# A change to a kernel

A Trainium2 kernel in Tile for eight cores. Each change is traced through the code before it is run; then its result is given, and at the end why.

## The inputs

From the reference program:

~~~python
kernel_name = 'mk_conv_preact_d2_conv_nchw64_r2_4a0ae2'
~~~

The reference program's inputs, by name, type and shape, before any split over the cores:

~~~text
x: bfloat16 [16, 32, 112, 112]
L1_conv_gn1_w: bfloat16 [32]
L1_conv_gn1_b: bfloat16 [32]
L1_conv_conv1_w: bfloat16 [32, 33, 3, 3]
L1_conv_conv1_b: bfloat16 [32]
L1_conv_gn2_w: bfloat16 [32]
L1_conv_gn2_b: bfloat16 [32]
L1_conv_conv2_w: bfloat16 [32, 33, 3, 3]
L1_conv_conv2_b: bfloat16 [32]
L1_conv_gn3_w: bfloat16 [32]
L1_conv_gn3_b: bfloat16 [32]
~~~

## The kernel

This version passes the check below.

~~~python
import numpy as np
import ml_dtypes
from concourse import mybir
import concourse.bass as bass
from concourse.replica_groups import get_dma_mask_from_physical
from concourse.libnrt import logical_to_physical_core_id, PhysicalAddress
F32 = mybir.dt.float32
BF = mybir.dt.bfloat16
ALU = mybir.AluOpType
AF = mybir.ActivationFunctionType
EPS = 1e-5
STEPS = 6
DT = 1.0 / STEPS
ACT_BANKS = (0, 1, 2)
DVE_BANKS = (3, 4, 5, 6)
NPIX = 112 * 112
EB = 8
def input_shard_spec():
    return {"x": (("core_a", "core_b", "hbm"), None, None, None)}
def _consts():
    n = 112
    k = np.arange(n)[:, None].astype(np.float64)
    m = np.arange(n)[None, :].astype(np.float64)
    d = np.cos(np.pi * (2.0 * m + 1.0) * k / (2.0 * n))
    s = np.full((n, 1), np.sqrt(2.0 / n))
    s[0, 0] = np.sqrt(1.0 / n)
    dct_t = (s * d).T
    ch = np.arange(128) % 32
    same = (ch[:, None] == ch[None, :]).astype(np.float32)
    g = np.concatenate([0.25 * same, same / (n * n), 0.25 * same * len(DVE_BANKS) / 7], axis=1).astype(np.float32)
    rep = (np.arange(32)[:, None] == ch[None, :]).astype(np.float32)
    sel = np.zeros((9, 3, 128), np.float32)
    for v in range(3):
        for t in (0, 1, 2):
            sel[3 * t, v, 0] = 1.0
            sel[3 * t + 2, v, 1] = 1.0
        if v == 1:
            sel[0:3, v, 2] = 1.0
            sel[0, v, 3] = -1.0
            sel[2, v, 4] = -1.0
        if v == 2:
            sel[6:9, v, 5] = 1.0
            sel[6, v, 6] = -1.0
            sel[8, v, 7] = -1.0
    ind = np.zeros((8, 6, 120), np.float32)
    for st in range(6):
        t = -st / STEPS
        ind[0, st, 0:8:2] = t
        ind[1, st, 1:8:2] = t
        e = ind[:, st, 8:]
        e[2, :] = t
        e[5, :] = t
        for r in (0, 3, 6):
            e[r, 0] = t
        for r in (1, 4, 7):
            e[r, 111] = t
    bf = ml_dtypes.bfloat16
    return dct_t.astype(bf), g, same.astype(bf), rep.astype(bf), sel.reshape(9, 384).astype(bf), ind.reshape(8, 720).astype(bf)
def kernel(tc, ins, outs):
    nc = tc.nc
    x, out = ins["x"], outs[0]
    PE, V, S, G = nc.tensor, nc.vector, nc.scalar, nc.gpsimd
    c_dct, c_g, c_same, c_rep, c_sel, c_ind = _consts()
    land = nc.dram_tensor("land", [16, 32, 112, 112], BF)
    with tc.sbuf_pool(name="sb", bufs=1) as sb, \
            tc.sbuf_pool(name="sm", bufs=4) as sm, \
            tc.psum_pool(name="psa", bufs=3) as psa, \
            tc.psum_pool(name="psb", bufs=3) as psb, \
            tc.psum_pool(name="pqa", bufs=1) as pqa, \
            tc.psum_pool(name="pqb", bufs=1) as pqb:
        ps, pq = (psa, psb), (pqa, pqb)
        d_dct = nc.inline_tensor(c_dct, name="c_dct")
        d_g = nc.inline_tensor(c_g, name="c_g")
        d_same = nc.inline_tensor(c_same, name="c_same")
        d_rep = nc.inline_tensor(c_rep, name="c_rep")
        d_sel = nc.inline_tensor(c_sel, name="c_sel")
        d_ind = nc.inline_tensor(c_ind, name="c_ind")
        dct = sb.tile([112, 112], BF, name="dct")
        gm = sb.tile([128, 384], F32, name="gm")
        same = sb.tile([128, 128], BF, name="same")
        rep = sb.tile([32, 128], BF, name="rep")
        sel = sb.tile([9, 3, 128], BF, name="sel")
        ind = sb.tile([128, 6, 120], BF, name="ind")
        wraw = [sb.tile([32, 33, 9], BF, name="wraw%d" % i) for i in range(2)]
        par = sb.tile([32, 6], BF, name="par")
        xh = [sb.tile([112, 32, 112], BF, name="xh%d" % i) for i in range(2)]
        xc = [sb.tile([128, 28, 112], BF, name="xc%d" % i) for i in range(2)]
        epst = sb.tile([128, 1], F32, name="epst")
        V.memset(epst[:], EPS)
        zero = sb.tile([128, 1], F32, name="zero")
        V.memset(zero[:], 0.0)
        warm = sb.tile([128, 1], F32, name="warm")
        S.activation(warm[:], epst[:], AF.Sqrt, bias=zero[:])
        G.memset(ind[:], 0.0)
        def load_x(i):
            nc.sync.dma_start(out=xh[i][:], in_=x[i].rearrange("c h w -> h c w"))
            for p in range(4):
                nc.sync.dma_start(out=xc[i][32 * p:32 * p + 32],
                                  in_=x[i].rearrange("c (i p) w -> p c i w", p=4)[p])
        nc.sync.dma_start(out=dct[:], in_=d_dct[:, :])
        load_x(0)
        nc.sync.dma_start(out=gm[:], in_=d_g[:, :])
        nc.sync.dma_start(out=same[:], in_=d_same[:, :])
        nc.sync.dma_start(out=rep[:], in_=d_rep[:, :])
        for j in range(2):
            nc.sync.dma_start(out=wraw[j][:].rearrange("o i t -> o (i t)"),
                              in_=ins["L1_conv_conv%d_w" % (j + 1)][:, :, :, :].rearrange("o i a b -> o (i a b)"))
        for j in range(3):
            nc.gpsimd.dma_start(out=par[:, 2 * j:2 * j + 1],
                                in_=ins["L1_conv_gn%d_w" % (j + 1)][:].rearrange("(c o) -> c o", o=1))
            nc.gpsimd.dma_start(out=par[:, 2 * j + 1:2 * j + 2],
                                in_=ins["L1_conv_gn%d_b" % (j + 1)][:].rearrange("(c o) -> c o", o=1))
        load_x(1)
        nc.sync.dma_start(out=sel[:].rearrange("a b c -> a (b c)"), in_=d_sel[:, :])
        nc.sync.dma_start(out=ind[0:8].rearrange("a b c -> a (b c)"), in_=d_ind[:, :])
        wb, wcor = [], []
        pp = sb.tile([128, 6], F32, name="pp")
        aw = sb.tile([128, 2], F32, name="aw")
        nbw = sb.tile([128, 2], F32, name="nbw")
        sg = sb.tile([128, 2], F32, name="sg")
        up = sb.tile([128, 4], F32, name="up")
        bk = sb.tile([128, 6, 2], F32, name="bk")
        def prep_weights():
            pv = pq[0].tile([128, 512], F32, name="pq")
            PE.matmul(pv[:, 0:6], lhsT=rep[:], rhs=par[:], start=True, stop=True)
            V.tensor_copy(pp[:], pv[:, 0:6])
            V.tensor_scalar(sg[:], pp[:, 0:4:2], 0.0, 2.0, op0=ALU.is_ge, op1=ALU.mult)
            V.tensor_scalar(sg[:], sg[:], -1.0, None, op0=ALU.add)
            V.tensor_tensor(aw[:], pp[:, 0:4:2], sg[:], op=ALU.mult)
            V.tensor_scalar(aw[:], aw[:], 1e-18, None, op0=ALU.max)
            V.reciprocal(nbw[:], aw[:])
            V.scalar_tensor_tensor(nbw[:], in0=nbw[:], scalar=-1.0, in1=pp[:, 1:4:2], op0=ALU.mult, op1=ALU.mult)
            V.tensor_scalar(up[:, 0:2], pp[:, 4:6], DT, None, op0=ALU.mult)
            V.tensor_scalar(up[:, 2:4], up[:, 0:2], sg[:, 0:1], None, op0=ALU.mult)
            V.memset(bk[:, 0], 0.0)
            for k in range(1, 6):
                V.tensor_scalar(bk[:, k, 0:1], up[:, 3:4], float(k), None, op0=ALU.mult)
                V.tensor_scalar(bk[:, k, 1:2], up[:, 3:4], 2.0 * k, None, op0=ALU.mult)
            idn = sb.tile([32, 32], BF, name="idn")
            V.tensor_scalar(idn[:], rep[:, 0:32], sg[0:32, 1:2], None, op0=ALU.mult)
            for j in range(2):
                ident = idn[:] if j == 0 else rep[:, 0:32]
                wp = sb.tile([32, 3, 5, 32], BF, name="wp%d" % j)
                G.memset(wp[:], 0.0)
                for dx in range(3):
                    G.tensor_copy(wp[:, dx, 1:4], wraw[j][:, 1:33, dx:9:3].rearrange("o i k -> o k i"))
                pw = pq[0].tile([128, 512], F32, name="pq")
                for dx in range(3):
                    for jj in range(2):
                        PE.matmul(pw[:, (dx * 2 + jj) * 32:(dx * 2 + jj) * 32 + 32],
                                  lhsT=wp[:, dx, 1 - jj:5 - jj, :], rhs=ident, start=True, stop=True)
                w = sb.tile([128, 3 + j, 3, 64], BF, name="wb%d" % j)
                wv = w[:].rearrange("p v a b -> p v (a b)")
                V.tensor_copy(wv[:, 0], pw[:, 0:192])
                V.tensor_copy(wv[0:64, 1], pw[64:128, 0:192])
                V.tensor_copy(wv[64:128, 1], pw[0:64, 0:192])
                if j == 0:
                    V.tensor_copy(wv[:, 2], wv[:, 1])
                    V.memset(w[0:32, 2, :, 0:32], 0.0)
                    V.memset(w[96:128, 2, :, 32:64], 0.0)
                else:
                    V.tensor_copy(wv[:, 2], wv[:, 0])
                    V.memset(w[0:32, 2, :, 0:32], 0.0)
                    V.tensor_copy(wv[:, 3], wv[:, 1])
                    V.memset(w[32:64, 3, :, 32:64], 0.0)
                wb.append(w)
                pt0 = pq[0].tile([128, 512], F32, name="pq")
                PE.matmul(pt0[0:9, 0:32], lhsT=wraw[j][:, 0, :], rhs=ident, start=True, stop=True)
                w0t = sb.tile([9, 32], BF, name="w0t%d" % j)
                V.tensor_copy(w0t[:], pt0[0:9, 0:32])
                pc = pq[0].tile([128, 512], F32, name="pq")
                for v in range(3):
                    PE.matmul(pc[:, 32 * v:32 * v + 32], lhsT=sel[:, v, :], rhs=w0t[:], start=True, stop=True)
                cs = []
                combos = ((0, 0), (2, 1)) if j == 0 else ((0, 0), (1, 0), (0, 2))
                for ci, (a, b) in enumerate(combos):
                    cw = sb.tile([128, 64], BF, name="cw%d%d" % (j, ci))
                    V.tensor_copy(cw[:, 0:32], pc[:, 32 * a:32 * a + 32])
                    V.tensor_copy(cw[:, 32:64], pc[:, 32 * b:32 * b + 32])
                    cs.append(cw)
                wcor.append(cs)
        def flat(ap):
            return ap.rearrange("p a b -> p (a b)")
        def stat_tail(im, tag, st, sa=None, px=None):
            tag += "ab"[im]
            pt = pq[im].tile([128, 512], F32, name="pq") if px is None else px
            pm = pt[:, 448:450]
            opened = px is not None
            def acc(col, n, lhs, rhs, stop):
                nonlocal opened
                for h in (0, 64):
                    PE.matmul(pm[h:h + 64, col:col + n], lhsT=lhs[:, h:h + 64], rhs=rhs, start=not opened, stop=stop,
                              skip_group_check=True)
                opened = True
            if sa is not None:
                n = len(ACT_BANKS)
                acc(0, 2, gm[:, 128:256], sa[:, n - 1:n + 1], False)
                for k in range(n - 1):
                    acc(0, 1, gm[:, 128:256], sa[:, k:k + 1], False)
            with tc.high_priority():
                mv = sm.tile([128, 2], F32, name="mv" + tag)
                V.bn_aggr(mv[:], st[:].rearrange("p a b -> p (a b)"))
                V.scalar_tensor_tensor(mv[:, 1:2], in0=mv[:, 0:1], scalar=mv[:, 0:1], in1=mv[:, 1:2],
                                       op0=ALU.mult, op1=ALU.add)
                acc(0, 2, gm[:, 0:128] if sa is None else gm[:, 256:384], mv[:], True)
                var = sm.tile([128, 4], F32, name="va" + tag)
                V.tensor_copy(var[:, 3:4], pm[:, 0:1])
                m = var[:, 3:4]
                V.scalar_tensor_tensor(var[:, 0:1], in0=m, scalar=m, in1=pm[:, 1:2],
                                       op0=ALU.mult, op1=ALU.subtract, reverse1=True)
                S.activation(var[:, 1:2], var[:, 0:1], AF.Sqrt, bias=epst[:, 0:1])
                V.reciprocal(var[:, 2:3], var[:, 1:2])
            return m, var
        def threshold(im, tag, sd, k, m):
            tau = sm.tile([128, 2], F32, name="tau" + tag + "ab"[im])
            V.scalar_tensor_tensor(tau[:, 0:1], in0=sd, scalar=nbw[:, k:k + 1], in1=m, op0=ALU.mult, op1=ALU.add)
            return tau
        def scale_weights(im, j, r):
            V.tensor_scalar(ws[im][j][:].rearrange("p v a b -> p (v a b)"), wb[j][:].rearrange("p v a b -> p (v a b)"),
                            r, aw[:, j:j + 1], op0=ALU.mult, op1=ALU.mult)
        yb = [sb.tile([128, 28, 112], BF, name="y%d" % i) for i in range(2)]
        x1b = [sb.tile([128, 28, 112], BF, name="x1%d" % i) for i in range(2)]
        hx = [sb.tile([128, 28, 112], BF, name="hx%d" % i) for i in range(2)]
        pb = [sb.tile([128, 28, 112], BF, name="pb%d" % i) for i in range(2)]
        tb = [sb.tile([128, 28, 112], BF, name="tb%d" % i) for i in range(2)]
        Sn = [[sb.tile([128, 28, 116], BF, name="s%d%d" % (i, k)) for k in range(2)] for i in range(2)]
        Tn = [[sb.tile([128, 28, 116], BF, name="t%d%d" % (i, k)) for k in range(2)] for i in range(2)]
        ws = [[sb.tile([128, 3 + j, 3, 64], BF, name="ws%d%d" % (i, j)) for j in range(2)] for i in range(2)]
        for i in range(2):
            for k in range(2):
                G.memset(Sn[i][k][:, :, 0:2], 0.0)
                G.memset(Sn[i][k][:, :, 114:116], 0.0)
        def norm(src, tau, dst, b0, b1, eng):
            d = dst[:, b0:b1, 2:114]
            if eng == "act":
                S.activation(d, src[:, b0:b1], AF.Relu, bias=tau[:, 1:2])
                return
            V.tensor_scalar(d, src[:, b0:b1], tau[:, 0:1], tau[:, 0:1], op0=ALU.max, op1=ALU.subtract)
        def dma(o, i):
            nc.sync.dma_start(out=o, in_=i)
        def early_y(im):
            s, t = Sn[im][0], Tn[im][0]
            G.tensor_copy(t[64:128, 0:1], s[64:128, 27:28])
            for b0, b1 in ((0, 4), (4, EB)):
                G.tensor_copy(t[0:64, b0:b1], s[0:64, b0:b1])
                a = max(b0, 1)
                G.tensor_copy(t[64:128, a:b1], s[64:128, a - 1:b1 - 1])
        def early_h(im):
            s, t = Sn[im][1], Tn[im][1]
            for b0, b1 in ((0, 4), (4, EB)):
                G.tensor_copy(t[64:128, b0:b1], s[64:128, b0:b1])
                G.tensor_copy(t[0:64, b0:b1], s[0:64, b0 + 1:b1 + 1])
        def late_y(im, b0, b1):
            s, t = Sn[im][0], Tn[im][0]
            dma(t[0:64, b0:b1], s[0:64, b0:b1])
            dma(t[64:128, b0:b1], s[64:128, b0 - 1:b1 - 1])
        def late_h(im, b0, b1):
            s, t = Sn[im][1], Tn[im][1]
            dma(t[64:128, b0:b1], s[64:128, b0:b1])
            e = min(b1, 27)
            dma(t[0:64, b0:e], s[0:64, b0 + 1:e + 1])
            if b1 == 28:
                dma(t[0:64, 27:28], s[0:64, 0:1])
        def conv(im, ci, step, st, sa, px=None):
            s, t = Sn[im][ci], Tn[im][ci]
            w = ws[im][ci]
            src = ((t, 1), (s, 0)) if ci == 0 else ((s, 0), (t, 1))
            corr = step > 0
            iN = ind[:, step, 0:8].rearrange("p (a b) -> p a b", b=2)
            iE = ind[:, step, 8:120]
            h = hx[im]
            for b in range(7):
                pt = ps[im].tile([128, 4, 112], F32, name="pt")
                ops = [[], []]
                for hf in range(2):
                    o = pt[64 * hf:64 * hf + 64]
                    seam = None
                    if hf == 0 and b == 0:
                        seam, wv, cv = 0, 2, wcor[ci][1]
                    elif ci == 1 and hf == 1 and b == 6:
                        seam, wv, cv = 3, 3, wcor[ci][2]
                    tl, wn = src[hf]
                    if seam is None:
                        r0, r1 = 0, 4
                    else:
                        r0, r1 = (1, 4) if seam == 0 else (0, 3)
                        for dx in range(3):
                            ops[hf].append((o[:, seam], w[:, wv, dx], tl[:, 4 * b + seam, dx + 1:dx + 113]))
                        if corr:
                            ops[hf].append((o[:, seam], cv[:], iE))
                    for dx in range(3):
                        ops[hf].append((o[:, r0:r1], w[:, wn, dx], tl[:, 4 * b + r0:4 * b + r1, dx + 1:dx + 113]))
                    if corr:
                        ops[hf].append((o[:, r0:r1, 0:112:111], wcor[ci][0][:], iN[:, r0:r1]))
                for q in range(max(len(ops[0]), len(ops[1]))):
                    for hf in range(2):
                        if q < len(ops[hf]):
                            oo, l, r = ops[hf][q]
                            PE.matmul(oo, lhsT=l, rhs=r, start=q == 0, stop=q == len(ops[hf]) - 1,
                                      skip_group_check=True)
                hb = h[:, 4 * b:4 * b + 4]
                if b in ACT_BANKS:
                    k = ACT_BANKS.index(b)
                    S.activation(hb, pt[:], AF.Copy, accum_out=sa[:, k:k + 1])
                    if b == ACT_BANKS[-1]:
                        S.activation(tb[im][:, 0:4 * b + 4], h[:, 0:4 * b + 4], AF.Square,
                                     accum_out=sa[:, k + 1:k + 2])
                else:
                    S.activation(hb, pt[:], AF.Copy)
                    V.bn_stats(st[:, b - DVE_BANKS[0]], flat(hb))
                if px is not None:
                    pr = pb[im][:, 4 * b:4 * b + 4]
                    G.tensor_tensor(pr, yb[im][:, 4 * b:4 * b + 4], hb, op=ALU.mult)
                    for h0 in (0, 64):
                        PE.matmul(px[h0:h0 + 64, 0:448], lhsT=same[:, h0:h0 + 64], rhs=flat(pr), start=b == 0, stop=b == 6,
                                  skip_group_check=True)
        def image(im):
            X = "ab"[im]
            st = sm.tile([128, 7, 6], F32, name="st" + X)
            for b in range(7):
                V.bn_stats(st[:, b], flat(xc[im][:, 4 * b:4 * b + 4]))
            o1 = sb.tile([112, 112, 32], BF, name="o1" + X)
            for g in range(8):
                pt = ps[im].tile([128, 4, 112], F32, name="pt")
                for c in range(4):
                    PE.matmul(pt[0:112, c], lhsT=xh[im][:, 4 * g + c, :], rhs=dct[:],
                              start=True, stop=True, skip_group_check=True)
                S.activation(o1[:, :, 4 * g:4 * g + 4].rearrange("p k c -> p c k"), pt[0:112], AF.Copy)
            m, vs = stat_tail(im, "x", st)
            yield "dct1"
            x1 = x1b[im]
            st = sm.tile([128, 7, 6], F32, name="st" + X)
            for b in range(7):
                pt = ps[im].tile([128, 4, 112], F32, name="pt")
                for k in range(4):
                    i = 4 * b + k
                    PE.matmul(pt[:, k], lhsT=o1[:, 4 * i:4 * i + 4, :], rhs=dct[:],
                              start=True, stop=True, skip_group_check=True)
                if b == 0:
                    V.memset(pt[0:32, 0, 0:1], 0.0)
                xb = flat(x1[:, 4 * b:4 * b + 4])
                V.scalar_tensor_tensor(xb, in0=flat(pt[:]), scalar=vs[:, 2:3],
                                       in1=flat(xc[im][:, 4 * b:4 * b + 4]), op0=ALU.mult, op1=ALU.add)
                V.bn_stats(st[:, b], xb)
            yield "dct2"
            m, vs = stat_tail(im, "y", st)
            v0 = sm.tile([128, 4], F32, name="v0" + X)
            V.tensor_tensor(v0[:, 0:1], vs[:, 2:3], sg[:, 0:1], op=ALU.mult)
            V.scalar_tensor_tensor(v0[:, 1:2], in0=m, scalar=-1.0, in1=v0[:, 0:1], op0=ALU.mult, op1=ALU.mult)
            y = yb[im]
            for b0, b1 in ((14, 28), (0, 14)):
                V.tensor_scalar(y[:, b0:b1], x1[:, b0:b1], v0[:, 0:1], v0[:, 1:2], op0=ALU.mult, op1=ALU.add)
            V.scalar_tensor_tensor(v0[:, 2:3], in0=vs[:, 0:1], scalar=vs[:, 2:3], in1=vs[:, 2:3],
                                   op0=ALU.mult, op1=ALU.mult)
            sd = sm.tile([128, 2], F32, name="sd" + X)
            S.activation(sd[:, 0:1], v0[:, 2:3], AF.Sqrt, bias=epst[:, 0:1])
            m = zero[:]
            vy = v0[:, 2:3]
            yield "y0"
            for step in range(STEPS):
                last = step == STEPS - 1
                with tc.high_priority():
                    V.reciprocal(sd[:, 1:2], sd[:, 0:1])
                    tau = threshold(im, "u", sd[:, 0:1], 0, m)
                    scale_weights(im, 0, sd[:, 1:2])
                    norm(y, tau, Sn[im][0], 27, 28, "dve")
                    norm(y, tau, Sn[im][0], 0, EB, "dve")
                    early_y(im)
                    for b0, b1 in ((EB, 16), (16, 27)):
                        norm(y, tau, Sn[im][0], b0, b1, "dve")
                        late_y(im, b0, b1 if b1 < 27 else 28)
                if last:
                    V.tensor_scalar(tb[im][:], y[:], sg[:, 0:1], None, op0=ALU.mult)
                    G.tensor_tensor(y[:], tb[im][:], x1[:], op=ALU.add)
                yield "norm1"
                st = sm.tile([128, len(DVE_BANKS), 6], F32, name="sv" + X)
                sa = sm.tile([128, 8], F32, name="sa" + X)
                conv(im, 0, step, st, sa)
                yield "conv1"
                m, vs = stat_tail(im, "c", st, sa)
                with tc.high_priority():
                    tau = threshold(im, "c", vs[:, 1:2], 1, m)
                    norm(hx[im], tau, Sn[im][1], 0, EB + 1, "dve")
                    scale_weights(im, 1, vs[:, 2:3])
                    early_h(im)
                    norm(hx[im], tau, Sn[im][1], EB + 1, 17, "dve")
                    late_h(im, EB, 16)
                    norm(hx[im], tau, Sn[im][1], 17, 28, "dve")
                    late_h(im, 16, 28)
                yield "norm2"
                st = sm.tile([128, len(DVE_BANKS), 6], F32, name="sv" + X)
                sa = sm.tile([128, 8], F32, name="sa" + X)
                px = None if last else pq[im].tile([128, 512], F32, name="pq")
                conv(im, 1, step, st, sa, px)
                yield "conv2"
                m, vs = stat_tail(im, "d", st, sa, px)
                u = 0 if last else 2
                sc = sm.tile([128, 2], F32, name="sc" + X)
                V.tensor_tensor(sc[:, 0:1], vs[:, 2:3], up[:, u:u + 1], op=ALU.mult)
                V.scalar_tensor_tensor(sc[:, 1:2], in0=m, scalar=sc[:, 0:1], in1=up[:, u + 1:u + 2],
                                       op0=ALU.mult, op1=ALU.subtract, reverse1=True)
                if not last:
                    sx = sm.tile([128, 4], F32, name="sx" + X)
                    S.activation(flat(pb[im][:, 0:4]), px[:, 0:448], AF.Copy, scale=2.0 / NPIX, accum_out=sx[:, 0:1])
                    V.scalar_tensor_tensor(sx[:, 1:2], in0=m, scalar=bk[:, step, 1:2], in1=sx[:, 0:1],
                                           op0=ALU.mult, op1=ALU.subtract, reverse1=True)
                    V.scalar_tensor_tensor(sx[:, 2:3], in0=vs[:, 0:1], scalar=sc[:, 0:1], in1=sx[:, 1:2],
                                           op0=ALU.mult, op1=ALU.add)
                    V.scalar_tensor_tensor(sx[:, 3:4], in0=sx[:, 2:3], scalar=sc[:, 0:1], in1=vy,
                                           op0=ALU.mult, op1=ALU.add)
                    vy = sx[:, 3:4]
                    sd = sm.tile([128, 2], F32, name="sd" + X)
                    S.activation(sd[:, 0:1], vy, AF.Sqrt, bias=epst[:, 0:1])
                t = tb[im]
                for ck, (b0, b1) in enumerate(((14, 28), (0, 14))):
                    V.tensor_scalar(t[:, b0:b1], hx[im][:, b0:b1], sc[:, 0:1], sc[:, 1:2], op0=ALU.mult, op1=ALU.add)
                    V.tensor_tensor(y[:, b0:b1], y[:, b0:b1], t[:, b0:b1], op=ALU.add)
                m = bk[:, step + 1, 0:1] if not last else None
                yield "end"
        prep_weights()
        a, b = image(0), image(1)
        for _ in range(5):
            next(a)
        pend = [b, a]
        while pend:
            for g in list(pend):
                if next(g, None) is None:
                    pend.remove(g)
        with tc.collective(replica_groups=[list(range(8))], shared_outs=[land[:]], sems=8) as cc:
            for arm in tc.SwitchCoreId([mybir.EngineType.Pool, mybir.EngineType.SP]):
                rank = arm.logical % 8
                tgt = logical_to_physical_core_id(arm.logical - rank, arm.node_id_4)
                pa = PhysicalAddress.from_phys(tgt, node_id=arm.node_id_4)
                if rank == 0:
                    cc.wait_entry_barrier(synchronizes=[land[:]])
                    for s in range(2):
                        for p in range(4):
                            nc.sync.dma_start(out=out[s].rearrange("c (i p) w -> p c i w", p=4)[p],
                                              in_=yb[s][32 * p:32 * p + 32])
                    for r in range(1, 8):
                        src = logical_to_physical_core_id(arm.logical + r, arm.node_id_4)
                        n = bin(get_dma_mask_from_physical(src, tgt)).count("1")
                        cc.wait_inc(cc.sems[r], 2 * n, acquire=[land[2 * r:2 * r + 2]])
                        nc.sync.dma_start(out=out[2 * r:2 * r + 2].rearrange("b c h w -> (b c) (h w)"),
                                          in_=land[2 * r:2 * r + 2].rearrange("b c h w -> (b c) (h w)"))
                else:
                    m = get_dma_mask_from_physical(int(arm) % 128, tgt)
                    bits = [i for i in range(16) if m >> i & 1]
                    n = len(bits) // 4
                    for s in range(2):
                        cc.remote_dma_fused([bass.RemoteDMATransfer(
                            dma_engine_mask=sum(1 << q for q in bits[n * p:n * p + n]),
                            srcs=[yb[s][32 * p:32 * p + 32].rearrange("c i w -> c (i w)")],
                            dsts=[bass.Dst(land[2 * rank + s].rearrange("c (i p) w -> p c i w", p=4)[p],
                                           rid=pa.rid, pnc=pa.pnc, write_sem=cc.sems[rank].sem)],
                            alu_op=bass.HOSTGEN_ALU_COPY) for p in range(4)])
~~~

## The check

Each version is built for the chip and then run in the instruction-level simulator with its race detector on. The run must end, and the outputs must be finite and agree with the reference within bounds. A version can fail by a data race, a semaphore race, a deadlock, NaN or inf, wrong values, a read of memory that it has not written, or a refusal by the build. The simulator fills memory that was never written with NaN and refuses most reads of bytes that still belong to an earlier tile. Tile gives a tile its slot at its first write; tiles of one tag take their slots in the order in which the code first writes them, while other ready work may be reordered; a deadlock over slots is found when the kernel is built.

## Change 1, to the kernel above

~~~diff
--- before.py
+++ after.py
@@ -11,8 +11,10 @@
 EPS = 1e-5
 STEPS = 6
 DT = 1.0 / STEPS
-ACT_BANKS = (0, 1, 2)
-DVE_BANKS = (3, 4, 5, 6)
+ORDER = ((1, 2, 3, 4, 5, 6, 0), (0, 1, 2, 3, 4, 5, 6))
+N_ACT = 3
+N_DVE = 7 - N_ACT
+DVE_PROD = (2, 4)
 NPIX = 112 * 112
 EB = 8
 def input_shard_spec():
@@ -27,7 +29,7 @@
     dct_t = (s * d).T
     ch = np.arange(128) % 32
     same = (ch[:, None] == ch[None, :]).astype(np.float32)
-    g = np.concatenate([0.25 * same, same / (n * n), 0.25 * same * len(DVE_BANKS) / 7], axis=1).astype(np.float32)
+    g = np.concatenate([0.25 * same, same / (n * n), 0.25 * same * N_DVE / 7], axis=1).astype(np.float32)
     rep = (np.arange(32)[:, None] == ch[None, :]).astype(np.float32)
     sel = np.zeros((9, 3, 128), np.float32)
     for v in range(3):
@@ -193,7 +195,7 @@
                               skip_group_check=True)
                 opened = True
             if sa is not None:
-                n = len(ACT_BANKS)
+                n = N_ACT
                 acc(0, 2, gm[:, 128:256], sa[:, n - 1:n + 1], False)
                 for k in range(n - 1):
                     acc(0, 1, gm[:, 128:256], sa[:, k:k + 1], False)
@@ -212,12 +214,14 @@
                 V.reciprocal(var[:, 2:3], var[:, 1:2])
             return m, var
         def threshold(im, tag, sd, k, m):
-            tau = sm.tile([128, 2], F32, name="tau" + tag + "ab"[im])
+            tau = sm.tile([128, 1], F32, name="tau" + tag + "ab"[im])
             V.scalar_tensor_tensor(tau[:, 0:1], in0=sd, scalar=nbw[:, k:k + 1], in1=m, op0=ALU.mult, op1=ALU.add)
             return tau
         def scale_weights(im, j, r):
-            V.tensor_scalar(ws[im][j][:].rearrange("p v a b -> p (v a b)"), wb[j][:].rearrange("p v a b -> p (v a b)"),
-                            r, aw[:, j:j + 1], op0=ALU.mult, op1=ALU.mult)
+            q = sm.tile([128, 1], F32, name="q%d" % j + "ab"[im])
+            V.tensor_tensor(q[:], r, aw[:, j:j + 1], op=ALU.mult)
+            S.activation(ws[im][j][:].rearrange("p v a b -> p (v a b)"), wb[j][:].rearrange("p v a b -> p (v a b)"),
+                         AF.Copy, scale=q[:, 0:1])
         yb = [sb.tile([128, 28, 112], BF, name="y%d" % i) for i in range(2)]
         x1b = [sb.tile([128, 28, 112], BF, name="x1%d" % i) for i in range(2)]
         hx = [sb.tile([128, 28, 112], BF, name="hx%d" % i) for i in range(2)]
@@ -230,37 +234,27 @@
             for k in range(2):
                 G.memset(Sn[i][k][:, :, 0:2], 0.0)
                 G.memset(Sn[i][k][:, :, 114:116], 0.0)
-        def norm(src, tau, dst, b0, b1, eng):
-            d = dst[:, b0:b1, 2:114]
-            if eng == "act":
-                S.activation(d, src[:, b0:b1], AF.Relu, bias=tau[:, 1:2])
-                return
-            V.tensor_scalar(d, src[:, b0:b1], tau[:, 0:1], tau[:, 0:1], op0=ALU.max, op1=ALU.subtract)
+        def norm(src, tau, dst, s0, d0, n, lo=0, hi=128):
+            V.tensor_scalar(dst[lo:hi, d0:d0 + n, 2:114], src[lo:hi, s0:s0 + n], tau[lo:hi, 0:1], tau[lo:hi, 0:1],
+                            op0=ALU.max, op1=ALU.subtract)
         def dma(o, i):
             nc.sync.dma_start(out=o, in_=i)
-        def early_y(im):
-            s, t = Sn[im][0], Tn[im][0]
-            G.tensor_copy(t[64:128, 0:1], s[64:128, 27:28])
-            for b0, b1 in ((0, 4), (4, EB)):
-                G.tensor_copy(t[0:64, b0:b1], s[0:64, b0:b1])
+        def pool(o, i):
+            G.tensor_copy(o, i)
+        def shift(im, ci, b0, b1, cp):
+            s, t = Sn[im][ci], Tn[im][ci]
+            if ci == 0:
+                cp(t[0:64, b0:b1], s[0:64, b0:b1])
                 a = max(b0, 1)
-                G.tensor_copy(t[64:128, a:b1], s[64:128, a - 1:b1 - 1])
-        def early_h(im):
-            s, t = Sn[im][1], Tn[im][1]
-            for b0, b1 in ((0, 4), (4, EB)):
-                G.tensor_copy(t[64:128, b0:b1], s[64:128, b0:b1])
-                G.tensor_copy(t[0:64, b0:b1], s[0:64, b0 + 1:b1 + 1])
-        def late_y(im, b0, b1):
-            s, t = Sn[im][0], Tn[im][0]
-            dma(t[0:64, b0:b1], s[0:64, b0:b1])
-            dma(t[64:128, b0:b1], s[64:128, b0 - 1:b1 - 1])
-        def late_h(im, b0, b1):
-            s, t = Sn[im][1], Tn[im][1]
-            dma(t[64:128, b0:b1], s[64:128, b0:b1])
-            e = min(b1, 27)
-            dma(t[0:64, b0:e], s[0:64, b0 + 1:e + 1])
-            if b1 == 28:
-                dma(t[0:64, 27:28], s[0:64, 0:1])
+                cp(t[64:128, a:b1], s[64:128, a - 1:b1 - 1])
+                if b0 == 0:
+                    cp(t[64:128, 0:1], s[64:128, 27:28])
+            else:
+                cp(t[64:128, b0:b1], s[64:128, b0:b1])
+                e = min(b1, 27)
+                cp(t[0:64, b0:e], s[0:64, b0 + 1:e + 1])
+                if b1 == 28:
+                    cp(t[0:64, 27:28], s[0:64, 0:1])
         def conv(im, ci, step, st, sa, px=None):
             s, t = Sn[im][ci], Tn[im][ci]
             w = ws[im][ci]
@@ -269,7 +263,7 @@
             iN = ind[:, step, 0:8].rearrange("p (a b) -> p a b", b=2)
             iE = ind[:, step, 8:120]
             h = hx[im]
-            for b in range(7):
+            for n, b in enumerate(ORDER[ci]):
                 pt = ps[im].tile([128, 4, 112], F32, name="pt")
                 ops = [[], []]
                 for hf in range(2):
@@ -299,21 +293,26 @@
                             PE.matmul(oo, lhsT=l, rhs=r, start=q == 0, stop=q == len(ops[hf]) - 1,
                                       skip_group_check=True)
                 hb = h[:, 4 * b:4 * b + 4]
-                if b in ACT_BANKS:
-                    k = ACT_BANKS.index(b)
-                    S.activation(hb, pt[:], AF.Copy, accum_out=sa[:, k:k + 1])
-                    if b == ACT_BANKS[-1]:
-                        S.activation(tb[im][:, 0:4 * b + 4], h[:, 0:4 * b + 4], AF.Square,
-                                     accum_out=sa[:, k + 1:k + 2])
+                if n < N_ACT:
+                    S.activation(hb, pt[:], AF.Copy, accum_out=sa[:, n:n + 1])
+                    if n == N_ACT - 1:
+                        b0 = 4 * ORDER[ci][0]
+                        S.activation(pb[im][:, b0:b0 + 4 * N_ACT], h[:, b0:b0 + 4 * N_ACT], AF.Square,
+                                     accum_out=sa[:, n + 1:n + 2])
+                elif n == 6:
+                    V.bn_stats(st[:, n - N_ACT], flat(pt[:]))
+                    S.activation(hb, pt[:], AF.Copy)
                 else:
                     S.activation(hb, pt[:], AF.Copy)
-                    V.bn_stats(st[:, b - DVE_BANKS[0]], flat(hb))
+                    V.bn_stats(st[:, n - N_ACT], flat(hb))
                 if px is not None:
-                    pr = pb[im][:, 4 * b:4 * b + 4]
-                    G.tensor_tensor(pr, yb[im][:, 4 * b:4 * b + 4], hb, op=ALU.mult)
+                    e = V if b in DVE_PROD else G
+                    e.tensor_tensor(tb[im][:, 4 * b:4 * b + 4], yb[im][:, 4 * b:4 * b + 4], hb, op=ALU.mult)
+            if px is not None:
+                for b in range(7):
                     for h0 in (0, 64):
-                        PE.matmul(px[h0:h0 + 64, 0:448], lhsT=same[:, h0:h0 + 64], rhs=flat(pr), start=b == 0, stop=b == 6,
-                                  skip_group_check=True)
+                        PE.matmul(px[h0:h0 + 64, 0:448], lhsT=same[:, h0:h0 + 64], rhs=flat(tb[im][:, 4 * b:4 * b + 4]),
+                                  start=b == 0, stop=b == 6, skip_group_check=True)
         def image(im):
             X = "ab"[im]
             st = sm.tile([128, 7, 6], F32, name="st" + X)
@@ -359,36 +358,48 @@
             yield "y0"
             for step in range(STEPS):
                 last = step == STEPS - 1
+                SN, TN = Sn[im][0], Tn[im][0]
                 with tc.high_priority():
+                    tau = threshold(im, "u", sd[:, 0:1], 0, m)
                     V.reciprocal(sd[:, 1:2], sd[:, 0:1])
-                    tau = threshold(im, "u", sd[:, 0:1], 0, m)
                     scale_weights(im, 0, sd[:, 1:2])
-                    norm(y, tau, Sn[im][0], 27, 28, "dve")
-                    norm(y, tau, Sn[im][0], 0, EB, "dve")
-                    early_y(im)
-                    for b0, b1 in ((EB, 16), (16, 27)):
-                        norm(y, tau, Sn[im][0], b0, b1, "dve")
-                        late_y(im, b0, b1 if b1 < 27 else 28)
+                    norm(y, tau, SN, 3, 3, 5)
+                    norm(y, tau, TN, 4, 4, 4, 0, 64)
+                    norm(y, tau, TN, 3, 4, 4, 64, 128)
+                    if step == 0:
+                        upd = lambda b0, b1: None
+                    upd(10, 19)
+                    norm(y, tau, SN, 8, 8, 11)
+                    shift(im, 0, 8, 12, pool)
+                    shift(im, 0, 12, 20, dma)
+                    upd(19, 28)
+                    norm(y, tau, SN, 19, 19, 9)
+                    shift(im, 0, 20, 28, dma)
+                    norm(y, tau, SN, 0, 0, 3)
+                    shift(im, 0, 0, 4, dma)
                 if last:
                     V.tensor_scalar(tb[im][:], y[:], sg[:, 0:1], None, op0=ALU.mult)
                     G.tensor_tensor(y[:], tb[im][:], x1[:], op=ALU.add)
                 yield "norm1"
-                st = sm.tile([128, len(DVE_BANKS), 6], F32, name="sv" + X)
+                st = sm.tile([128, N_DVE, 6], F32, name="sv" + X)
                 sa = sm.tile([128, 8], F32, name="sa" + X)
                 conv(im, 0, step, st, sa)
                 yield "conv1"
                 m, vs = stat_tail(im, "c", st, sa)
+                SN, TN, h = Sn[im][1], Tn[im][1], hx[im]
                 with tc.high_priority():
+                    scale_weights(im, 1, vs[:, 2:3])
                     tau = threshold(im, "c", vs[:, 1:2], 1, m)
-                    norm(hx[im], tau, Sn[im][1], 0, EB + 1, "dve")
-                    scale_weights(im, 1, vs[:, 2:3])
-                    early_h(im)
-                    norm(hx[im], tau, Sn[im][1], EB + 1, 17, "dve")
-                    late_h(im, EB, 16)
-                    norm(hx[im], tau, Sn[im][1], 17, 28, "dve")
-                    late_h(im, 16, 28)
+                    norm(h, tau, SN, 0, 0, 5)
+                    norm(h, tau, TN, 1, 0, 4, 0, 64)
+                    norm(h, tau, TN, 0, 0, 4, 64, 128)
+                    norm(h, tau, SN, 5, 5, 8)
+                    shift(im, 1, 4, 8, pool)
+                    norm(h, tau, SN, 13, 13, 15)
+                    shift(im, 1, 8, 16, dma)
+                    shift(im, 1, 16, 28, dma)
                 yield "norm2"
-                st = sm.tile([128, len(DVE_BANKS), 6], F32, name="sv" + X)
+                st = sm.tile([128, N_DVE, 6], F32, name="sv" + X)
                 sa = sm.tile([128, 8], F32, name="sa" + X)
                 px = None if last else pq[im].tile([128, 512], F32, name="pq")
                 conv(im, 1, step, st, sa, px)
@@ -411,10 +422,15 @@
                     vy = sx[:, 3:4]
                     sd = sm.tile([128, 2], F32, name="sd" + X)
                     S.activation(sd[:, 0:1], vy, AF.Sqrt, bias=epst[:, 0:1])
-                t = tb[im]
-                for ck, (b0, b1) in enumerate(((14, 28), (0, 14))):
-                    V.tensor_scalar(t[:, b0:b1], hx[im][:, b0:b1], sc[:, 0:1], sc[:, 1:2], op0=ALU.mult, op1=ALU.add)
-                    V.tensor_tensor(y[:, b0:b1], y[:, b0:b1], t[:, b0:b1], op=ALU.add)
+                def upd(b0, b1, sc=sc):
+                    t = tb[im][:, b0:b1]
+                    V.tensor_scalar(t, hx[im][:, b0:b1], sc[:, 0:1], sc[:, 1:2], op0=ALU.mult, op1=ALU.add)
+                    V.tensor_tensor(y[:, b0:b1], y[:, b0:b1], t, op=ALU.add)
+                with tc.high_priority():
+                    upd(0, 10)
+                    if last:
+                        upd(10, 19)
+                        upd(19, 28)
                 m = bk[:, step + 1, 0:1] if not last else None
                 yield "end"
         prep_weights()
~~~

### Trace

1. Hunks in order.
   - Constants: `ORDER`, `N_ACT`, `N_DVE` and `DVE_PROD` replace the bank tuples. `g` and `stat_tail` use the counts.
   - `threshold`: tau becomes one column wide.
   - `scale_weights`: a new tag `q0a`..`q1b` in `sm`; the scaling moves to ScalarE.
   - `norm`: takes source row, destination row, count and partition range, and may now write `Tn` directly.
   - `early_*`/`late_*` become `shift` with a copier, `pool` or `dma`.
   - `conv`: bank order, Square output into `pb`, `bn_stats` from PSUM for the last bank, products in `tb`, px matmuls after the bank loop.
   - Step loop: new row pieces, with `upd` partly deferred into the next step.

2. Constants and statistics. Is the count of banks still consistent? `N_DVE` = 4, so the third block of `g` is scaled by 4/7 as before. For ci 0 the positions n = 0,1,2 are banks 1,2,3. `b0 = 4 * ORDER[ci][0]` = 4, and Square covers rows 4 to 15, exactly those banks. For ci 1 it covers rows 0 to 11. `st` indices run from 3-3=0 to 6-3=3. `acc(0, 2, ..., sa[:, n - 1:n + 1], False)` reads columns 2 and 3, written by n=2 and by Square. All columns have a writer.

3. `scale_weights`. Is q written before it is read, and legal? `V.tensor_tensor(q[:], r, aw[:, j:j + 1])` writes [128,1] in SBUF. ScalarE then takes it as `scale`, which the Trainium skill's ScalarE page allows as a per-partition pointer operand. Input and output are SBUF tiles of equal shape. Slots: one q per step and tag, bufs=4, each read once. It closes.

4. Conv's PSUM reads. At n=6, `V.bn_stats(..., flat(pt[:]))` and `S.activation(hb, pt[:], AF.Copy)` both read one bank. Overlapping reads by two engines collide, as the skill's PSUM page says. Tile orders two engines on a bank of one tensor, so these two are serialized. The output per bank is 448 fp32, or 1792 bytes, within a 2 KiB bank.

5. Products and px. `tb` rows 4b to 4b+3 are written by V for b=2,4 and by G otherwise, then read by the two matmuls per b. GpSimd reads `yb` and `hb`, both in SBUF. px starts at b=0 and stops at b=6, and the loop keeps 0..6. `upd` later overwrites `tb`, a tracked write after read. Square writes `pb`, and the later px evacuation also writes `pb`; nothing needs the old bytes.

6. `upd` in the step loop. In step 0 it is the empty lambda, since `y` was computed whole before `yield "y0"`. From step 1, `upd(0, 10)` runs at the end of the previous step, then `upd(10,19)` precedes the norm of rows 8 to 18, and `upd(19,28)` precedes the norm of rows 19 to 27. The default `sc=sc` binds the tile of that step; `sm` has four slots per tag. In the last step all three pieces run. Rows 0 to 27 are each updated once.

7. Row coverage for ci 0, step 0. Writes to SN in order: `norm(y, tau, SN, 3, 3, 5)` gives rows 3 to 7; `norm(y, tau, SN, 8, 8, 11)` gives `dst[8:19]`, rows 8 to 18; then `norm(y, tau, SN, 19, 19, 9)` gives 19 to 27; last, rows 0 to 2. Which rows do the shifts read?
   - `shift(im, 0, 8, 12, pool)`: lower rows 8 to 11, upper rows 7 to 10. Written.
   - `shift(im, 0, 12, 20, dma)`: `cp(t[64:128, a:b1], s[64:128, a - 1:b1 - 1])` reads rows 11 to 18, written. But `cp(t[0:64, b0:b1], s[0:64, b0:b1])` reads rows 12 to 19.
   Row 19 of `s` is written only by the norm issued two lines later. Dependencies follow program order, so the DMA does not wait for that norm; the norm waits for the DMA.

8. What does row 19 hold then? In step 0 the only earlier writes to row 19 of `Sn[im][0]` are `G.memset(Sn[i][k][:, :, 0:2], 0.0)` and columns 114 to 115. Columns 2 to 113 of row 19 have no writer. `sb` has bufs=1 and each name is its own tag, so the bytes are fresh NaN fill. Unless the read is reported as unwritten, the DMA puts NaN into `t[0:64, 19]`. No later shift repairs it: `shift(im, 0, 20, 28, dma)` starts at row 20. Conv bank 4, half 0, reads `tl[:, 16:20, ...]` from t. In later steps the row would be one step stale.

9. Direct writes into TN. `norm` writes columns `2:114` only. Formerly every row of T came from whole-row copies of S, which carried the zeroed halo columns. Now `norm(y, tau, TN, 4, 4, 4, 0, 64)` and `norm(y, tau, TN, 3, 4, 4, 64, 128)` fill rows 4 to 7 with no copy over them: the shifts cover 8 to 27 and 0 to 3. Who writes columns 0, 1, 114 and 115 of those rows? The memset loop names only `Sn[i][k]`, and no line memsets `Tn`. Nothing does.

10. First consumer. `ORDER[0]` begins with b=1. Half 0 uses `src[0]` = (t, 1), `seam` None, r0=0, r1=4. The first op has dx=0: `tl[:, 4:8, 1:113]`. Column 1 of rows 4 to 7 was never written, on all 128 partitions. At dx=2, `3:115` also takes column 114. The matmul's edge outputs become NaN even where a weight is zero. ScalarE copies the bank to `hx` with `accum_out=sa[:, 0:1]`, so the mean becomes NaN and `stat_tail` spreads it over the 32 channel groups.

11. ci 1 has the same hole. `norm(h, tau, TN, 1, 0, 4, 0, 64)` and `norm(h, tau, TN, 0, 0, 4, 64, 128)` fill rows 0 to 3, columns 2 to 113 only; shifts cover 4 to 27. Half 1 of bank 0 reads t, and column 1 is unwritten. Row coverage there is sound: rows 5 to 12 are normed before `shift(im, 1, 4, 8, pool)` reads up to 8, and 13 to 27 before the DMAs.

12. Weighing. Two certain faults meet in step 0 on every schedule: the unwritten halo columns in T at the first conv bank, and row 19 moved by DMA before its norm. No build refusal, race or slot cycle appears in the printed lines. Both rest on fresh bytes that the simulator fills with NaN rather than on another tile's bytes, so the forecast is that NaN surfaces on the way, at the first conv; a report as an unwritten read is the nearest alternative.

Verdict before the run: it produces NaN or inf (chance of passing: 3 in 100).

### Result

The version read memory that it had not written, or went out of bounds.

~~~text
concourse.bass_interp.WorkerFailure: Worker process crashed during simulation: 1 (exit code 1), 2 (exit code 1), 3 (exit code 1), 4 (exit code 1), 5 (exit code 1), 6 (exit code 1), 7 (exit code 1), 8 (exit code 1)
Worker 1 raised RuntimeError: Attempt to read data for sbuf tensor t00_176 (id: 42) accessed memory that's partially uninitialized
(The other workers' errors are in this exception's `raised`, and on stderr.)
~~~

## Trying a fix

Steps 9 and 10 found it: `t00_176` is `Tn[0][0]`, whose rows 4 to 7 lack halo columns when `conv` reads `tl[:, 4:8, 1:113]`. Step 11 names the twin in `Tn[i][1]`, steps 7 and 8 the early read of row 19. T needs zeroed halos, and the DMA split must fall at 19.

~~~diff
--- before.py
+++ after.py
@@ -235,4 +235,6 @@
                 G.memset(Sn[i][k][:, :, 0:2], 0.0)
                 G.memset(Sn[i][k][:, :, 114:116], 0.0)
+                G.memset(Tn[i][k][:, :, 0:2], 0.0)
+                G.memset(Tn[i][k][:, :, 114:116], 0.0)
         def norm(src, tau, dst, s0, d0, n, lo=0, hi=128):
             V.tensor_scalar(dst[lo:hi, d0:d0 + n, 2:114], src[lo:hi, s0:s0 + n], tau[lo:hi, 0:1], tau[lo:hi, 0:1],
@@ -372,8 +374,8 @@
                     norm(y, tau, SN, 8, 8, 11)
                     shift(im, 0, 8, 12, pool)
-                    shift(im, 0, 12, 20, dma)
+                    shift(im, 0, 12, 19, dma)
                     upd(19, 28)
                     norm(y, tau, SN, 19, 19, 9)
-                    shift(im, 0, 20, 28, dma)
+                    shift(im, 0, 19, 28, dma)
                     norm(y, tau, SN, 0, 0, 3)
                     shift(im, 0, 0, 4, dma)
~~~

The memsets supply every halo column that `norm` leaves out, and later row copies rewrite them with zeros from S. The first DMA shift now reads S rows 11 to 18, the second rows 18 to 27, all normed beforehand; T rows 8 to 27 stay covered once. No tile or slot is added. What remains is a hidden fault in the `tb` products, the px group or the deferred `upd`; their recount shows none, so a pass is likely. Chance of passing: 88 in 100.

The patched version passed the check.

The run confirms that the three edits together pass the check; the patched version was not run on a chip. The patch cures the fault and keeps the direct writes. Moving row 19 into the second DMA shift makes it wait for the later norm, as it must. "later row copies rewrite them with zeros from S" is false for T rows 4 to 7 of ci 0 and 0 to 3 of ci 1: there only the new memsets supply the zeros. Neither hunk was tested alone.

## Why change 1 failed

The rule comes from the code and the check: most reads, those of these matmuls and DMAs included, need an earlier writer for each byte. Before the change, `early_y`, `late_y`, `early_h` and `late_h` copied whole rows of S into T, zeroed columns included. The same rule decides row 19: of the writers of its source, a copy waits only for those earlier in program order. On a chip the edge products would take leftover SBUF bytes instead of padding zeros, so harm is likely (not run).

The trace in hindsight. The cause was right, but the form ranked first, NaN, was not; the unwritten read was only named as the nearest alternative. Steps 9 and 10 decided it.

Step 10, "The matmul's edge outputs become NaN", does not describe this run: the simulator refused a read of T, so no such product reached `accum_out`. Step 12, "the forecast is that NaN surfaces on the way", is false for the same reason.

Step 8's "puts NaN into `t[0:64, 19]`" is not shown by the message. Its row count holds: lower rows 12 to 19 are read while S is normed only through 18. The patched version lacks that fault: its DMA shifts cover T rows 12 to 18, then 19 to 27.

To carry over. When a whole-row copy is replaced by a direct write of the interior columns, check who writes the padding columns of the new destination. When row pieces are recut, check that each copy's last source row is written by an earlier line.
